# A change to a kernel

A Trainium2 kernel in Tile for eight cores. Each change is traced through the code before it is run; then its result is given, and at the end why.

## The inputs

From the reference program:

~~~python
kernel_name = 'mk_metaformer_d2_conv_nchw128_f904db'
~~~

The reference program's inputs, by name, type and shape, before any split over the cores:

~~~text
x: bfloat16 [32, 128, 32, 32]
L0_conv_gamma: bfloat16 [128]
L0_conv_beta: bfloat16 [128]
L0_conv_w_in: bfloat16 [256, 128]
L0_conv_b_in: bfloat16 [256]
L0_conv_w_ih: bfloat16 [512, 256]
L0_conv_b_ih: bfloat16 [512]
L0_conv_w_hh: bfloat16 [512, 512]
L0_conv_b_hh: bfloat16 [512]
L0_conv_w_out: bfloat16 [128, 512]
L0_conv_b_out: bfloat16 [128]
L0_ffn_router_w: bfloat16 [128, 8]
L0_ffn_router_b: bfloat16 [8]
L0_ffn_expert_w: bfloat16 [8, 128, 128]
L0_ffn_expert_b: bfloat16 [8, 128]
L1_conv_kernel: bfloat16 [128, 9, 1, 128]
L1_conv_bias: bfloat16 [128]
L1_ffn_W: bfloat16 [128, 128]
L1_ffn_V: bfloat16 [128, 128]
L1_ffn_gamma: bfloat16 [128]
L1_ffn_beta: bfloat16 [128]
~~~

## The kernel

This version passes the check below.

~~~python
from contextlib import ExitStack
import concourse.bass as bass
from concourse import mybir
from concourse.libnrt import PhysicalAddress, get_dma_mask_from_physical, logical_to_physical_core_id
from concourse.masks import make_identity
F32, F16, BF = mybir.dt.float32, mybir.dt.float16, mybir.dt.bfloat16
I32 = mybir.dt.int32
AF = mybir.ActivationFunctionType
ALU = mybir.AluOpType
AX = mybir.AxisListType
PSUM = bass.MemoryType.PSUM
GROUPS = [list(range(8))]
WARM = 28
WARM1 = 6
WARM_PE = 36
LATE = range(4, 8)
L, NC_ = 64, 64
TOL = 2.0 ** -7
SM = dict(gamma=0, beta=1, b_in=2, b_ih=4, b_hh=8, b_out=12, cb=13, g1=14, b1=15)
def input_shard_spec():
    return {"x": (("core_a", "core_b", "hbm"), None, None, None)}
def kernel(tc, ins, outs):
    nc = tc.nc
    mm, act, dve, pool = nc.tensor.matmul, nc.scalar.activation, nc.vector, nc.gpsimd
    out = outs[0]
    with tc.tile_pool(name="keep", bufs=1) as kp, tc.tile_pool(name="wk", bufs=2) as wk, \
            tc.tile_pool(name="pr", bufs=2, space=PSUM) as pr, tc.tile_pool(name="pw", bufs=4, space=PSUM) as pw:
        rnn_scope = ExitStack()
        rn = rnn_scope.enter_context(tc.tile_pool(name="rnn", bufs=1))
        dr = rnn_scope.enter_context(tc.tile_pool(name="dr", bufs=3, space=bass.MemoryType.DRAM))
        pre_scope = ExitStack()
        pre = pre_scope.enter_context(tc.tile_pool(name="pre", bufs=1))
        wide = [False, 0]
        def ps(long=False):
            if wide[0]:
                if long:
                    return pr.tile([128, 512], F32, name="accA")
                wide[1] += 1
                if wide[1] % 3 == 0:
                    return pr.tile([128, 512], F32, name="accB")
            return pw.tile([128, 512], F32, name="w")
        x_sb = kp.tile([128, 4096], BF, name="x_sb")
        for i in range(4):
            (nc.sync, nc.scalar)[i % 2].dma_start(out=x_sb[:, i * 1024:(i + 1) * 1024], in_=ins["x"][i].rearrange("c h w -> c (h w)"))
        idf = kp.tile([128, 128], F32, name="idf")
        make_identity(nc, idf[:])
        win_r = pre.tile([128, 2, 128], BF, name="win_r")
        nc.sync.dma_start(out=win_r[:], in_=ins["L0_conv_w_in"].rearrange("(m p) k -> p m k", p=128))
        wih_r = pre.tile([128, 4, 256], BF, name="wih_r")
        nc.scalar.dma_start(out=wih_r[:], in_=ins["L0_conv_w_ih"].rearrange("(m p) k -> p m k", p=128))
        wbig = pre.tile([128, 4, 512], BF, name="wbig")
        nc.sync.dma_start(out=wbig[:], in_=ins["L0_conv_w_hh"].rearrange("(m p) k -> p m k", p=128))
        smb = kp.tile([128, 16], BF, name="smb")
        for n_, (key, name, n) in enumerate((
                ("gamma", "L0_conv_gamma", 1), ("beta", "L0_conv_beta", 1), ("b_in", "L0_conv_b_in", 2),
                ("b_ih", "L0_conv_b_ih", 4), ("b_hh", "L0_conv_b_hh", 4), ("b_out", "L0_conv_b_out", 1),
                ("cb", "L1_conv_bias", 1), ("g1", "L1_ffn_gamma", 1), ("b1", "L1_ffn_beta", 1))):
            nc.sync.dma_start(out=smb[:, SM[key]:SM[key] + n], in_=ins[name].rearrange("(j p) -> p j", p=128))
        wout_r = kp.tile([128, 512], BF, name="wout_r")
        nc.sync.dma_start(out=wout_r[:], in_=ins["L0_conv_w_out"][:, :])
        rw = kp.tile([128, 8], BF, name="rw")
        nc.sync.dma_start(out=rw[:], in_=ins["L0_ffn_router_w"][:, :])
        rb1 = kp.tile([1, 8], BF, name="rb1")
        nc.sync.dma_start(out=rb1[:], in_=ins["L0_ffn_router_b"].rearrange("(o e) -> o e", o=1))
        ew = kp.tile([128, 8, 128], BF, name="ew")
        nc.sync.dma_start(out=ew[:], in_=ins["L0_ffn_expert_w"].rearrange("e d c -> d e c"))
        eb = kp.tile([128, 128], BF, name="eb")
        pool.memset(eb[:], 0.0)
        nc.sync.dma_start(out=eb[8:16, :], in_=ins["L0_ffn_expert_b"][:, :])
        ck = kp.tile([128, 9, 128], BF, name="ck")
        nc.sync.dma_start(out=ck[:], in_=ins["L1_conv_kernel"].rearrange("c k o d -> c (k o) d"))
        w1r = kp.tile([128, 128], BF, name="w1r")
        nc.sync.dma_start(out=w1r[:], in_=ins["L1_ffn_W"][:, :])
        v1r = kp.tile([128, 128], BF, name="v1r")
        nc.sync.dma_start(out=v1r[:], in_=ins["L1_ffn_V"][:, :])
        tch = kp.tile([128, 1], F32, name="tch")
        dve.memset(tch[:], 1.0)
        act(tch[:], tch[:], AF.Sqrt)
        one = kp.tile([128, 128], BF, name="one")
        dve.memset(one[:], 1.0)
        onef = kp.tile([128, 1], F32, name="onef")
        dve.memset(onef[:], 1.0)
        avg = kp.tile([128, 1], BF, name="avg")
        dve.memset(avg[:], 1.0 / 128)
        eps6 = kp.tile([128, 1], F32, name="eps6")
        dve.memset(eps6[:], 1e-6)
        nh = kp.tile([128, 32], F32, name="nh")
        dve.memset(nh[:], -0.5)
        idb = kp.tile([128, 128], BF, name="idb")
        idh = kp.tile([128, 128], F16, name="idh")
        cen = kp.tile([128, 128], BF, name="cen")
        dve.tensor_scalar(out=cen[:], in0=idf[:], scalar1=1.0 / 128, scalar2=None, op0=ALU.subtract)
        cenf = kp.tile([128, 128], F32, name="cenf")
        dve.tensor_scalar(out=cenf[:], in0=idf[:], scalar1=1.0 / 128, scalar2=None, op0=ALU.subtract)
        dve.tensor_copy(idb[:], idf[:])
        dve.tensor_copy(idh[:], idf[:])
        rbp = kp.tile([128, 4, 8], F32, name="rbp")
        for e in range(8):
            pool.memset(rbp[:, :, e:e + 1], -1e-6 * e)
        xg = rn.tile([128, 64, 4, 66], F16, name="xg")
        pool.memset(xg[:, :, :, 0:2], 0.0)
        gt = [kp.tile([128, 512], F16, name=f"gt{i}") for i in range(4)]
        for i in range(4):
            pool.memset(gt[i][:], 0.0)
        def center(xs, n, stat_rhs=None):
            pc = ps()
            mm(pc[:, 0:n], lhsT=cen[:], rhs=xs, start=True, stop=True)
            xc = wk.tile([128, 512], F16, name="xc", bufs=4)
            act(xc[:, 0:n], pc[:, 0:n], AF.Copy)
            yield 1
            sq = wk.tile([128, 512], BF, name="sq")
            act(sq[:, 0:n], pc[:, 0:n], AF.Square)
            yield 1
            pl = ps()
            plv = pl[:, 0:64].rearrange("p (j e) -> p j e", j=4)
            for j in range(n // 128):
                if stat_rhs is not None:
                    mm(plv[:, j, 0:8], lhsT=xc[:, j * 128:(j + 1) * 128], rhs=stat_rhs, start=True, stop=True)
                mm(plv[:, j, 8:9], lhsT=sq[:, j * 128:(j + 1) * 128], rhs=avg[:], start=True, stop=True)
            return xc, plv
        def rstd(plv, n, eps, dt):
            v = wk.tile([128, 4], F32, name="v4", bufs=4)
            j = n // 128
            act(v[:, 0:j], plv[:, 0:j, 8], AF.Copy, bias=eps)
            r = wk.tile([128, 4], dt, name="r4" + ("h" if dt == F16 else "f"), bufs=4)
            pool.tensor_tensor(out=r[:, 0:j], in0=v[:, 0:j], in1=nh[:, 0:j], op=ALU.pow)
            return r
        def spread(r, n=512, pr_=None):
            if pr_ is None:
                pr_ = ps()
            for j in range(n // 128):
                mm(pr_[:, j * 128:(j + 1) * 128], lhsT=r[:, j:j + 1].broadcast_to([128, 128]), rhs=idh[:], start=True, stop=True)
            return pr_
        ln0 = rn.tile([128, 64, 64], F16, name="ln0")
        sq0 = pre.tile([128, 8, 512], BF, name="sq0")
        r0 = kp.tile([128, 32], F16, name="r0")
        s0 = kp.tile([128, 32], F32, name="s0")
        bsum = kp.tile([128, 2, 8], F32, name="bsum")
        whh = kp.tile([128, 4, 512], BF, name="whh")
        wih = kp.tile([128, 2, 512], BF, name="wih")
        wou = kp.tile([128, 4, 128], BF, name="wou")
        win = kp.tile([128, 256], F32, name="win")
        wv1 = kp.tile([128, 2, 128], BF, name="wv1")
        w1T, v1T = wv1[:, 0, :], wv1[:, 1, :]
        pl0 = [pr.tile([128, 16], F32, name="accA"), pr.tile([128, 16], F32, name="accB")]
        dm = pr.tile([128, 128], F32, name="accB")
        def warm(k):
            for _ in range(k):
                mm(dm[:], lhsT=one[:], rhs=one[:], start=True, stop=True)
        def win_transpose():
            p = ps()
            for m in range(2):
                mm(p[:, m * 128:(m + 1) * 128], lhsT=win_r[:, m, :], rhs=idb[:], start=True, stop=True)
            dve.tensor_copy(win[:], p[:, 0:256])
        def transpose(w, k):
            p = ps()
            for m in range(4):
                mm(p[:, m * 128:(m + 1) * 128], lhsT=w[:, m, k * 128:(k + 1) * 128], rhs=idb[:], start=True, stop=True)
            return p
        def sqrts(h):
            sl = slice(16 * h, 16 * h + 16)
            act(s0[:, sl], pl0[h][:], AF.Sqrt, bias=eps6[:])
            with nc.allow_low_precision("fp16 is enough for a scale"):
                dve.reciprocal(out=r0[:, sl], in_=s0[:, sl])
        def variance(j):
            pc = ps()
            mm(pc[:], lhsT=cen[:], rhs=x_sb[:, j * 512:(j + 1) * 512], start=True, stop=True)
            act(sq0[:, j], pc[:], AF.Square)
        def varsum(j):
            for i in range(4):
                c = 4 * (j % 4) + i
                mm(pl0[j // 4][:, c:c + 1], lhsT=sq0[:, j, i * 128:(i + 1) * 128], rhs=avg[:], start=True, stop=True)
        def scale(j):
            pr_ = spread(r0[:, 4 * j:4 * j + 4])
            dve.scalar_tensor_tensor(out=ln0[:, :, 8 * j:8 * (j + 1)].rearrange("c p k -> c k p"),
                                     in0=pr_[:].rearrange("c (k p) -> c k p", p=64), scalar=1.0,
                                     in1=x_sb[:, j * 512:(j + 1) * 512].rearrange("c (k p) -> c k p", p=64),
                                     op0=ALU.mult, op1=ALU.mult, accum_out=bsum[:, 0, j:j + 1])
        def square(j):
            pc = ps()
            mm(pc[:], lhsT=cen[:], rhs=ln0[:, :, 8 * j:8 * j + 8], start=True, stop=True)
            jq = wk.tile([128, 512], BF, name="jk")
            act(jq[:], pc[:], AF.Square, accum_out=bsum[:, 1, j:j + 1])
        ENG = {mybir.EngineType.PE, mybir.EngineType.Activation, mybir.EngineType.DVE}
        order = ExitStack()
        order.enter_context(tc.manual_schedule(engines=ENG))
        warm(24)
        variance(0)
        variance(1)
        for j in range(2, 8):
            varsum(j - 2)
            variance(j)
            if j == 5:
                win_transpose()
                sqrts(0)
            warm(4)
        scale(0)
        scale(1)
        varsum(6)
        varsum(7)
        sqrts(1)
        for j in range(2, 8):
            scale(j)
            square(j - 2)
        square(6)
        square(7)
        psm = ps()
        mm(psm[:, 0:8], lhsT=cenf[:], rhs=bsum[:, 0, :], start=True, stop=True)
        part0 = kp.tile([128, 2], F32, name="part0")
        dve.tensor_reduce(out=part0[:, 0:1], in_=psm[:, 0:8], axis=AX.X, op=ALU.add)
        dve.tensor_reduce(out=part0[:, 1:2], in_=bsum[:, 1, :], axis=AX.X, op=ALU.add)
        sm = kp.tile([128, 16], F32, name="sm")
        dve.tensor_copy(sm[:], smb[:])
        bg = kp.tile([128, 4], F32, name="bg")
        dve.tensor_tensor(out=bg[:], in0=sm[:, 4:8], in1=sm[:, 8:12], op=ALU.add)
        for k in range(2):
            act(wih[:, k, :], transpose(wih_r, k)[:], AF.Copy)
        for k in range(2):
            act(whh[:, k, :], transpose(wbig, k)[:], AF.Copy)
        pw2 = transpose(wbig, 2)
        warm(24)
        act(tch[:], tch[:], AF.Tanh)
        def allreduce(part, tag, k=2):
            every = kp.tile([128, 8, k], F32, name="every" + tag)
            tot = kp.tile([128, k], F32, name="tot" + tag)
            with tc.collective(replica_groups=GROUPS, shared_outs=[every[:]], sems=1) as cc:
                (recv,) = cc.sems
                inc = cc.remote_dma_broadcast_einops(every[:], part[:], remote_sem=recv, repeat="R p f -> S p R f")
                cc.wait_inc(recv, inc, acquire=[every[:]])
            dve.tensor_reduce(out=tot[:], in_=every[:].rearrange("p r f -> p f r"), axis=AX.X, op=ALU.add)
            return tot
        def bn_affine(s1, s2, g, b, tag, now=None):
            mv = kp.tile([128, 6], F32, name="mv" + tag)
            n = 1.0 / 32768
            dve.scalar_tensor_tensor(out=mv[:, 2:3], in0=s1, scalar=n * n, in1=s1, op0=ALU.mult, op1=ALU.mult)
            dve.scalar_tensor_tensor(out=mv[:, 2:3], in0=s2, scalar=n, in1=mv[:, 2:3], op0=ALU.mult, op1=ALU.subtract)
            dve.tensor_scalar(out=mv[:, 2:3], in0=mv[:, 2:3], scalar1=0.0, scalar2=1e-5, op0=ALU.max, op1=ALU.add)
            pool.tensor_tensor(out=mv[:, 1:2], in0=mv[:, 2:3], in1=nh[:, 0:1], op=ALU.pow)
            if now:
                now(mv[:, 1:2])
            dve.tensor_scalar(out=mv[:, 4:5], in0=s1, scalar1=-n, scalar2=None, op0=ALU.mult)
            dve.tensor_tensor(out=mv[:, 3:4], in0=mv[:, 1:2], in1=g, op=ALU.mult)
            dve.scalar_tensor_tensor(out=mv[:, 5:6], in0=mv[:, 4:5], scalar=mv[:, 3:4], in1=b, op0=ALU.mult, op1=ALU.add)
            return mv[:, 3:4], mv[:, 5:6]
        wg = kp.tile([128, 256], F32, name="wg")
        dve.tensor_scalar(out=wg[:], in0=win[:], scalar1=sm[:, 0:1], scalar2=None, op0=ALU.mult)
        tot0 = allreduce(part0, "0")
        wa = kp.tile([128, 256], F16, name="wa")
        wz = kp.tile([128, 256], F16, name="wz")
        def weights0(r):
            dve.tensor_copy(whh[:, 2, :], pw2[:])
            dve.tensor_scalar(out=wa[:], in0=wg[:], scalar1=r, scalar2=None, op0=ALU.mult)
            pz0 = ps()
            mm(pz0[:, 0:256], lhsT=cen[:], rhs=wa[:], start=True, stop=True)
            act(wz[:, 0:128], pz0[:, 0:128], AF.Copy)
            act(wz[:, 128:256], pz0[:, 128:256], AF.Copy)
        a0, c0 = bn_affine(tot0[:, 0:1], tot0[:, 1:2], sm[:, 0:1], sm[:, 1:2], "0", weights0)
        pb = ps()
        for m in range(2):
            mm(pb[:, m:m + 1], lhsT=win[:, m * 128:(m + 1) * 128], rhs=c0, start=True, stop=True)
        bz = kp.tile([128, 2], F32, name="bz")
        dve.tensor_tensor(out=bz[:], in0=pb[:, 0:2], in1=sm[:, 2:4], op=ALU.add)
        dve.tensor_copy(whh[:, 3, :], transpose(wbig, 3)[:])
        def misc():
            p = ps()
            for k in range(4):
                mm(p[:, k * 128:(k + 1) * 128], lhsT=wout_r[:, k * 128:(k + 1) * 128], rhs=idb[:], start=True, stop=True)
            dve.tensor_copy(wou[:].rearrange("p a b -> p (a b)"), p[:])
            yield 1
            p = ps()
            mm(p[:, 256:384], lhsT=w1r[:], rhs=idb[:], start=True, stop=True)
            mm(p[:, 384:512], lhsT=v1r[:], rhs=idb[:], start=True, stop=True)
            dve.tensor_copy(wv1[:].rearrange("p a b -> p (a b)"), p[:, 256:512])
            yield 1
            prb = ps()
            mm(prb[:, 0:8], lhsT=one[0:1, :], rhs=rb1[:], start=True, stop=True)
            dve.tensor_tensor(out=rbp[:], in0=rbp[:], in1=prb[:, None, 0:8].broadcast_to([128, 4, 8]), op=ALU.add)
            yield 1
            pvv = ps()
            mm(pvv[:, 0:128], lhsT=v1r[:], rhs=v1r[:], start=True, stop=True)
            vab = wk.tile([128, 128], F32, name="vab")
            vrs = kp.tile([128, 1], F32, name="vrs")
            act(vab[:], pvv[:, 0:128], AF.Abs, accum_out=vrs[:])
            dve.tensor_scalar(out=bad[:, 0:1], in0=vrs[:], scalar1=1.21, scalar2=None, op0=ALU.is_gt)
        flg = kp.tile([1, 1], I32, name="flg")
        bad = kp.tile([128, 2], F32, name="bad")
        order.close()
        pre_scope.close()
        rn2 = rnn_scope.enter_context(tc.tile_pool(name="rnn2", bufs=1, reuse_waits="tile"))
        HA = rn2.tile([128, L, 2, NC_], F16, name="HA")
        HB = rn2.tile([128, L, 2, NC_], F16, name="HB")
        t2 = kp.tile([128, L, NC_], F16, name="t2")
        ln = kp.tile([128, L, NC_], F16, name="ln")
        order = ExitStack()
        order.enter_context(tc.manual_schedule(engines=ENG))
        hwA = [kp.tile([128, 2, NC_], F16, name=f"hwA{i}") for i in range(2)]
        hwB = [kp.tile([128, 2, NC_], F16, name=f"hwB{i}") for i in range(2)]
        def gates(p0, np_):
            n = 64 * np_
            inp = wk.tile([128, 2, 512], F16, name="inp")
            for m in range(2):
                pz = ps()
                mm(pz[:, 0:n], lhsT=wz[:, m * 128:(m + 1) * 128], rhs=ln0[:, p0:p0 + np_, :], start=True, stop=True)
                th = wk.tile([128, 512], F32, name="th")
                act(th[:, 0:n], pz[:, 0:n], AF.Tanh, bias=bz[:, m:m + 1])
                dve.scalar_tensor_tensor(out=inp[:, m, 0:n], in0=pz[:, 0:n], scalar=bz[:, m:m + 1], in1=th[:, 0:n],
                                         op0=ALU.add, op1=ALU.subtract)
                yield m + 1
            for m in range(4):
                pg = ps()
                for k in range(2):
                    mm(pg[:, 0:n], lhsT=wih[:, k, m * 128:(m + 1) * 128], rhs=inp[:, k, 0:n], start=k == 0, stop=k == 1)
                dst = xg[:, p0:p0 + np_, m, 2:66]
                src = pg[:, 0:n].rearrange("c (p k) -> c p k", p=np_)
                if m % 2 == 0:
                    act(dst, src, AF.Identity, bias=bg[:, m:m + 1])
                else:
                    dve.tensor_scalar(out=dst, in0=src, scalar1=bg[:, m:m + 1], scalar2=None, op0=ALU.add)
                if m % 2:
                    yield 1
        def step(p, shift, hin, hout):
            o = 1 if shift else 2
            g = xg[:, p, :, o:o + NC_]
            if hin is None:
                act(hout[0], g[:, 0:2, :], AF.Tanh)
                act(hout[1], g[:, 2:4, :], AF.Tanh)
                return
            acc = [pr.tile([128, 2, NC_], F32, name="accA"), pr.tile([128, 2, NC_], F32, name="accB")]
            for s in range(2):
                mm(acc[s][:], lhsT=idh[:], rhs=g[:, 2 * s:2 * s + 2, :], start=True, stop=False, skip_group_check=True)
            def w(k, m, last=False):
                mm(acc[m // 2][:, m % 2, :], lhsT=whh[:, k, m * 128:(m + 1) * 128], rhs=hin[k // 2][:, k % 2, :],
                   start=False, stop=last, skip_group_check=True)
            for k in range(2):
                for m in range(4):
                    w(k, m)
            for s in range(2):
                for k in (2, 3):
                    for m in (2 * s, 2 * s + 1):
                        w(k, m, k == 3)
                act(hout[s], acc[s][:], AF.Tanh)
        def post(p0, np_, by_dma, ig):
            P = slice(p0, p0 + np_)
            n, nj = 64 * np_, np_ // 2
            po = ps()
            for k in range(4):
                h = (HA if k < 2 else HB)[:, P, k % 2, :]
                mm(po[:, 0:n], lhsT=wou[:, k, :], rhs=h, start=k == 0, stop=k == 3)
                if k == 1:
                    yield 1
            t = wk.tile([128, 512], F16, name="t", bufs=4)
            dve.scalar_tensor_tensor(out=t[:, 0:n].rearrange("c (p k) -> c p k", p=np_), in0=po[:, 0:n].rearrange("c (p k) -> c p k", p=np_),
                                     scalar=sm[:, 12:13], in1=x_sb[:].rearrange("c (k p) -> c p k", p=L)[:, P, :],
                                     op0=ALU.add, op1=ALU.add)
            yield 2
            xc, plv = yield from center(t[:, 0:n], n, rw[:])
            rs = rstd(plv, n, 1e-5, F32)
            yield 2
            J = slice(0, nj)
            lg = wk.tile([128, 4, 8], F32, name="lg")
            dve.tensor_tensor(out=lg[:, J], in0=plv[:, J, 0:8], in1=rs[:, J, None].broadcast_to([128, nj, 8]), op=ALU.mult)
            dve.tensor_tensor(out=lg[:, J], in0=lg[:, J], in1=rbp[:, J], op=ALU.add)
            m8 = wk.tile([128, 4, 8], F32, name="m8")
            for j in range(nj):
                dve.max(m8[:, j, :], lg[:, j, :])
            s2 = wk.tile([128, 4, 1], F32, name="s2")
            dve.tensor_tensor(out=s2[:, J], in0=m8[:, J, 0:1], in1=m8[:, J, 1:2], op=ALU.add)
            u = wk.tile([128, 4, 8], F32, name="u")
            dve.scalar_tensor_tensor(out=u[:, J], in0=lg[:, J], scalar=2.0, in1=s2[:, J].broadcast_to([128, nj, 8]), op0=ALU.mult, op1=ALU.subtract)
            mk = wk.tile([128, 4, 8], F32, name="mk")
            dve.tensor_tensor(out=mk[:, J], in0=lg[:, J], in1=m8[:, J, 1:2].broadcast_to([128, nj, 8]), op=ALU.is_ge)
            mr = wk.tile([128, 4, 8], F32, name="mr")
            dve.tensor_tensor(out=mr[:, J], in0=mk[:, J], in1=rs[:, J, None].broadcast_to([128, nj, 8]), op=ALU.mult)
            yield 2
            act(u[:, J], u[:, J], AF.Sigmoid)
            gg = wk.tile([128, 4, 16], F16, name="gg", bufs=3)
            dve.tensor_tensor(out=gg[:, J, 0:8], in0=mr[:, J], in1=u[:, J], op=ALU.mult)
            dve.tensor_tensor(out=gg[:, J, 8:16], in0=mk[:, J], in1=u[:, J], op=ALU.mult)
            yield 2
            g16 = gt[ig]
            pt = ps()
            for j in range(nj):
                mm(pt[0:16, j * 128:(j + 1) * 128], lhsT=gg[:, j, :], rhs=idh[:], start=True, stop=True)
            act(g16[0:16, 0:n], pt[0:16, 0:n], AF.Copy)
            ga = wk.tile([128, 8, 512], F16, name="ga")
            for k, e in enumerate(by_dma):
                (nc.sync, nc.gpsimd)[k % 4 == 3].dma_start(out=ga[:, e, 0:n], in_=g16[e:e + 1, None, 0:n].broadcast_to([1, 128, n]))
            if len(by_dma) == 8:
                yield 4
            pes = [wk.tile([128, 512], F16, name=f"pe{e}") for e in range(8)]
            def experts(py, es, first=False):
                if first:
                    mm(py[:, 0:n], lhsT=eb[:], rhs=g16[:, 0:n], start=True, stop=False)
                for e in es:
                    mm(py[:, 0:n], lhsT=ew[:, e, :], rhs=pes[e][:, 0:n], start=False, stop=e == 7)
            py = None
            for e in range(0, 8, 2):
                pgs = []
                for e_ in (e, e + 1):
                    if e_ in by_dma:
                        g_ = ga[:, e_, 0:n]
                    else:
                        pg = ps()
                        for j in range(nj):
                            mm(pg[:, j * 128:(j + 1) * 128], lhsT=gg[:, j, e_:e_ + 1].broadcast_to([128, 128]), rhs=idh[:],
                               start=True, stop=True)
                        g_ = pg[:, 0:n]
                        if e_ % 2:
                            act(ga[:, e_, 0:n], g_, AF.Copy)
                            g_ = ga[:, e_, 0:n]
                    pgs.append(g_)
                for e_, g_ in zip((e, e + 1), pgs):
                    dve.tensor_tensor(out=pes[e_][:, 0:n], in0=g_, in1=xc[:, 0:n], op=ALU.mult)
                yield 1
                if e == 2:
                    py = ps(True)
                if e >= 2:
                    experts(py, (e - 2, e - 1), e == 2)
            experts(py, (6, 7))
            t2b = t2[:, P, :].rearrange("c p k -> c (p k)")
            dve.tensor_tensor(out=t2b, in0=py[:, 0:n], in1=t[:, 0:n], op=ALU.add)
            yield 2
            xc2, plv2 = yield from center(t2b, n)
            r2 = rstd(plv2, n, 1e-6, F16)
            yield 2
            pr2 = spread(r2, n)
            dve.tensor_tensor(out=ln[:, P, :].rearrange("c p k -> c (p k)"), in0=pr2[:, 0:n], in1=xc2[:, 0:n], op=ALU.mult)
        BLOCKS = {8: (0, 0), 16: (8, 1), 24: (16, 2), 32: (24, 3), 40: (32, 0), 48: (40, 1), 56: (48, 2), 60: (56, 3), 64: (60, 0)}
        slots = {}
        def run(gen, slot, at_most=None):
            slots.setdefault(slot, []).append(gen)
        def flush(slot):
            for gen in slots.pop(slot, ()):
                wait = next(gen, -1)
                if wait != -1:
                    run(gen, slot + (wait or 1))
        def zero_first(h):
            dve.memset(h.rearrange("p a (i k) -> p a i k", k=16)[:, :, :, 0:1], 0.0)
        g = gates(36, 2)
        next(g), next(g)
        warm(16)
        for _ in g:
            pass
        def first():
            for p0, np_, wait in ((38, 2, 0), (40, 4, 1), (44, 4, 2)):
                g = gates(p0, np_)
                next(g), next(g)
                yield wait
                next(g)
                if wait:
                    yield 1
                next(g)
                if p0 != 40:
                    yield 1
        f = first()
        next(f)
        run(f, 0)
        for p0, np_, at in ((48, 8, 6), (56, 8, 10), (0, 8, 14), (8, 8, 18), (16, 8, 23), (24, 8, 28), (32, 4, 34)):
            run(gates(p0, np_), at)
        run(misc(), 15)
        hin = None
        for i in range(WARM):
            hout = (hwA[i % 2][:], hwB[i % 2][:])
            step(L - WARM + i, True, hin, hout)
            hin = hout
            flush(i)
        h0 = (kp.tile([128, 2, NC_], F16, name="h0A"), kp.tile([128, 2, NC_], F16, name="h0B"))
        for s in range(2):
            dve.tensor_copy(h0[s][:], hin[s])
            zero_first(h0[s][:])
        guess = hin
        hin = (h0[0][:], h0[1][:])
        for p_ in range(L):
            hout = (HA[:, p_, :, :], HB[:, p_, :, :])
            step(p_, False, hin, hout)
            hin = hout
            if p_ + 1 in BLOCKS:
                b = BLOCKS[p_ + 1]
                run(post(b[0], p_ + 1 - b[0], range(8) if b[0] < 56 else LATE, b[1]), WARM + p_)
            if p_ < L - 1:
                flush(WARM + p_)
        order.close()
        wide[0] = True
        for i in range(WARM + L - 1, max(slots) + 60):
            flush(i)
        assert not slots
        wide[0] = False
        cbr = kp.tile([128, 128], BF, name="cbr")
        pool.memset(cbr[:], 0.0)
        nc.sync.dma_start(out=cbr[0:1, :], in_=ins["L1_conv_bias"].rearrange("(o c) -> o c", o=1))
        cin = [[kp.tile([128, 2, 40], BF, name=f"cin{g}{i}") for i in range(2)] for g in range(2)]
        for g in range(2):
            for i in range(2):
                pool.memset(cin[g][i][:], 0.0)
        x2 = kp.tile([128, 4, 1024], F16, name="x2")
        wxp = kp.tile([128, 4, 8 + 1024], F16, name="wxp")
        pool.memset(wxp[:, :, 0:8], 0.0)
        TAILS = {3: (0, 4), 7: (4, 4), 11: (8, 4), 15: (12, 4), 19: (16, 4), 23: (20, 4), **{r: (r - 1, 2) for r in (25, 27, 29, 31)}}
        w1s = kp.tile([128, len(TAILS)], F32, name="w1s")
        w2s = kp.tile([128, len(TAILS)], F32, name="w2s")
        def row(a, g, r):
            i = slice(2 * g, 2 * g + 2) if g is not None else slice(0, 4)
            return a[:, 32 * (r % 2):32 * (r % 2) + 32, :].rearrange("c p (i k) -> c i k p", k=16)[:, i, r // 2, :]
        ended = [0]
        xls = []
        def tail(r, nr, ib):
            n, last = 128 * nr, r >= 28
            pc = ps()
            mm(pc[:, 0:n], lhsT=cen[:], rhs=x2[:, :, r * 32:(r + nr) * 32], start=True, stop=True)
            xc = wk.tile([128, 512], F16, name="xc", bufs=4)
            sq = wk.tile([128, 512], BF, name="sq")
            if last:
                act(sq[:, 0:n], pc[:, 0:n], AF.Square)
                dve.tensor_copy(xc[:, 0:n], pc[:, 0:n])
            else:
                act(xc[:, 0:n], pc[:, 0:n], AF.Copy)
                yield 1
                act(sq[:, 0:n], pc[:, 0:n], AF.Square)
            yield 2
            pl = ps()[:, 0:64] if nr == 4 else pc[:, 256:320]
            plv = pl.rearrange("p (j e) -> p j e", j=4)
            for j in range(nr):
                mm(plv[:, j, 8:9], lhsT=sq[:, j * 128:(j + 1) * 128], rhs=avg[:], start=True, stop=True)
            rs = rstd(plv, n, 1e-5, F16)
            yield 3
            pr_ = spread(rs, n, None if nr == 4 else pc)
            yield 1
            xl = wk.tile([128, 512], F16, name="xl", bufs=5)
            xls.append(xl)
            for h in range(0, n, 256):
                dve.tensor_tensor(out=xl[:, h:h + 256], in0=pr_[:, h:h + 256], in1=xc[:, h:h + 256], op=ALU.mult)
                yield 1
            yield 1
            ended[0] += ended[0] > 0
            pq = pr.tile([128, 512], F32, name=("accA", "accB")[ended[0] % 2]) if ended[0] else ps()
            mm(pq[:, 0:n], lhsT=w1T, rhs=xl[:, 0:n], start=True, stop=True)
            wx, pqv = wxp[:, :, 8 + r * 32:8 + (r + nr) * 32], pq[:, 0:n].rearrange("c (i t) -> c i t", i=4)
            if r >= 16:
                dve.tensor_scalar(out=wx, in0=pqv, scalar1=1.0, scalar2=0.0, op0=ALU.mult, op1=ALU.add, accum_out=w1s[:, ib:ib + 1])
            else:
                act(wx, pqv, AF.Copy, accum_out=w1s[:, ib:ib + 1])
            yield 1
            jk = wk.tile([128, 512], BF, name="jk")
            act(jk[:, 0:n], pq[:, 0:n], AF.Square, accum_out=w2s[:, ib:ib + 1])
        def conv():
            with tc.manual_schedule(engines=ENG):
                for g in range(2):
                    dve.tensor_copy(cin[g][0][:, :, 4:36], row(ln, g, 0))
                for r in range(32):
                    pcv = [pr.tile([128, 2, 32], F32, name="accA" if g == 0 else "accB") for g in range(2)]
                    y = wk.tile([128, 4, 32], F16, name="y", bufs=6)
                    for g in range(2):
                        mm(pcv[g][:], lhsT=cbr[:], rhs=one[:, 0:64], start=True, stop=False)
                        for k in range(9):
                            mm(pcv[g][:], lhsT=ck[:, k, :], rhs=cin[g][r % 2][:, :, k:k + 32], start=False, stop=k == 8)
                        if r < 31:
                            dve.scalar_tensor_tensor(out=cin[g][(r + 1) % 2][:, :, 4:36], in0=pcv[g][:], scalar=0.0,
                                                     in1=row(ln, g, r + 1), op0=ALU.max, op1=ALU.add)
                        act(y[:, 2 * g:2 * g + 2, :], pcv[g][:], AF.Relu)
                    pool.tensor_tensor(out=x2[:, :, r * 32:(r + 1) * 32], in0=row(t2, None, r), in1=y[:], op=ALU.add)
                    if r in TAILS:
                        run(tail(*TAILS[r], list(TAILS).index(r)), r + (r < 30) + (r < 28))
                    if r < 31:
                        flush(r)
            ended[0] = 1
            for r in range(31, max(slots) + 20):
                flush(r)
            assert not slots
        slots = {}
        conv()
        df = kp.tile([128, 2, 2, NC_ - 1], F16, name="df")
        vm = kp.tile([128, 1], F32, name="vm")
        for s in range(2):
            dve.tensor_tensor(out=df[:, s], in0=guess[s][:, :, 1:NC_], in1=hin[s][:, :, 0:NC_ - 1], op=ALU.subtract)
        dve.tensor_reduce(out=vm[:], in_=df[:].rearrange("p a b c -> p (a b c)"), axis=AX.X, op=ALU.max, apply_absolute_value=True)
        dve.tensor_scalar(out=bad[:, 1:2], in0=vm[:], scalar1=TOL, scalar2=None, op0=ALU.is_le)
        dve.tensor_scalar(out=bad[:, 1:2], in0=bad[:, 1:2], scalar1=0.5, scalar2=None, op0=ALU.is_lt)
        ys = [kp.tile([128, 128], F16, name=f"ys{i}") for i in range(4)]
        for i in range(4):
            pool.memset(ys[i][:], 0.0)
        yw = [[kp.tile([128, 128], F16, name=f"yw{i}{j}") for j in range(2)] for i in range(4)]
        def vin(i, p, shift):
            o = (0 if shift else 8) + p
            pa = pr.tile([128, 128], F32, name="accA" if i == 0 else "accB") if i < 2 else ps()[:, 0:128]
            mm(pa[:], lhsT=idh[:], rhs=wxp[:, i, o:o + 1017:8], start=True, stop=False)
            return pa
        def vstep(pa, yin, yout):
            mm(pa[:], lhsT=v1T, rhs=yin, start=False, stop=True)
            act(yout, pa[:], AF.Sigmoid)
        def chain(i, ym, outb):
            cur = ys[i][:]
            steps = [(p, True) for p in range(8 - WARM1, 8)] + [(p, False) for p in range(8)]
            pa = vin(i, *steps[0])
            yield
            for n_, (p, shift) in enumerate(steps):
                y = yw[i][p % 2][:] if shift else ym[i][:, p, :]
                vstep(pa, cur, y)
                cur = y
                if p == 7 and shift:
                    dve.memset(cur[:, 0:1], 0.0)
                yield
                if n_ + 1 < len(steps):
                    pa = vin(i, *steps[n_ + 1])
                if not shift:
                    dve.tensor_tensor(out=outb[i][:, p::8], in0=x2[:, i, p::8], in1=cur, op=ALU.add)
                yield
        def norm1(tag):
            part1 = kp.tile([128, 3], F32, name="part1" + tag)
            dve.tensor_reduce(out=part1[:, 0:1], in_=w1s[:], axis=AX.X, op=ALU.add)
            dve.tensor_reduce(out=part1[:, 1:2], in_=w2s[:], axis=AX.X, op=ALU.add)
            dve.tensor_tensor(out=part1[:, 2:3], in0=bad[:, 0:1], in1=bad[:, 1:2], op=ALU.add)
            tot1 = allreduce(part1, "1" + tag, 3)
            a1, c1 = bn_affine(tot1[:, 0:1], tot1[:, 1:2], sm[:, 14:15], sm[:, 15:16], "1" + tag)
            for i in range(4):
                dve.tensor_scalar(out=wxp[:, i, 8:], in0=wxp[:, i, 8:], scalar1=a1, scalar2=c1, op0=ALU.mult, op1=ALU.add)
            return tot1
        dst = out.rearrange("(r i) c h w -> i c r (h w)", i=4)
        rnn_scope.close()
        with tc.tile_pool(name="l1", bufs=1) as l1:
            tot1 = norm1("")
            ym = [l1.tile([128, 8, 128], F16, name=f"ym{i}") for i in range(4)]
            outb = [l1.tile([128, 1024], BF, name=f"outb{i}") for i in range(4)]
            with tc.manual_schedule(engines={mybir.EngineType.PE, mybir.EngineType.Activation}):
                chains = [chain(i, ym, outb) for i in range(4)]
                pd = ps()
                for _ in range(WARM_PE):
                    mm(pd[:, 0:128], lhsT=w1T, rhs=xls[-1][:, 0:128], start=True, stop=True)
                next(chains[0]), next(chains[1])
                n_ = 0
                while chains:
                    at = chains[:2] + (chains[2 + n_ % 2:3 + n_ % 2] if n_ else [])
                    if n_ in (1, 2):
                        next(at[-1])
                    n_ += 1
                    for half in range(2):
                        for c_ in at:
                            if next(c_, -1) == -1 and c_ in chains:
                                chains.remove(c_)
                pf = ps()
                mm(pf[0:1, 0:1], lhsT=tot1[:, 2:3], rhs=onef[:], start=True, stop=True)
            dve.tensor_scalar(out=flg[:], in0=pf[0:1, 0:1], scalar1=0.5, scalar2=None, op0=ALU.is_gt)
            order = ExitStack()
            order.enter_context(tc.manual_schedule(engines={mybir.EngineType.SP, mybir.EngineType.Pool}))
            ev = [l1.tile([128, 7, 1024], BF, name=f"ev{i}") for i in range(4)]
            hear = l1.tile([128, 8, 2], F32, name="hear")
            pieces = [(i, p, p + n_) for i, n_ in ((0, 32), (1, 64), (2, 64), (3, 64)) for p in range(0, 128, n_)]
            pieces[2:4] = [(0, 64, 128)]
            nsem = len(pieces)
            with tc.collective(replica_groups=GROUPS, shared_outs=[e_[:] for e_ in ev] + [hear[:]], sems=nsem + 1) as cc:
                inc = cc.remote_dma_broadcast_einops(hear[:], bad[:], remote_sem=cc.sems[nsem], repeat="R p f -> S p R f")
                for arm in tc.SwitchCoreId([mybir.EngineType.Pool, mybir.EngineType.SP], n=128):
                    me, chip = arm.logical % 8, arm.logical - arm.logical % 8
                    cores = [PhysicalAddress.from_phys(logical_to_physical_core_id(chip + r, 0)) for r in range(8)]
                    masks = [get_dma_mask_from_physical(c_.phys, cores[0].phys) if r else 0 for r, c_ in enumerate(cores)]
                    if me:
                        for k, (i, p, q_) in enumerate(pieces):
                            cc.remote_dma(ev[i][p:q_, me - 1, :], outb[i][p:q_, :], remote_sem=cc.sems[k], pid=cores[0].pnc,
                                          routing_id=cores[0].rid, dma_engine_mask=masks[me])
                    else:
                        cc.wait_entry_barrier(synchronizes=[])
                        for k, (i, p, q_) in enumerate(pieces):
                            for o in {0: (0, 1), 5: (2, 3)}.get(k, ()):
                                (nc.sync, nc.gpsimd)[o % 2].dma_start(out=dst[o][:, 0, :], in_=outb[o][:])
                            cc.wait_inc(cc.sems[k], sum(m_.bit_count() for m_ in masks), acquire=[ev[i][p:q_]])
                            nc.sync.dma_start(out=dst[i][p:q_, 1:8, :], in_=ev[i][p:q_])
                cc.wait_inc(cc.sems[nsem], inc, acquire=[hear[:]])
        redo = nc.values_load(flg[:], min_val=0, max_val=1)
        order.close()
        with tc.If(redo > 0, preferred_fallthrough_block=False):
            with tc.tile_pool(name="fb", bufs=1) as fb:
                xg = fb.tile([128, 64, 4, 66], F16, name="xg2")
                pool.memset(xg[:, :, :, 0:2], 0.0)
                ln0 = fb.tile([128, 64, 64], F16, name="ln02")
                HA = fb.tile([128, L, 2, NC_], F16, name="HA2")
                HB = fb.tile([128, L, 2, NC_], F16, name="HB2")
                for j in range(8):
                    scale(j)
                for q_ in range(8):
                    for _ in gates(8 * q_, 8):
                        pass
                for s_ in range(2):
                    dve.memset((HA, HB)[s_][:, L - 1, :, :], 0.0)
                with tc.For_i(0, 16, 1):
                    for s_ in range(2):
                        dve.tensor_copy(h0[s_][:, :, 1:NC_], (HA, HB)[s_][:, L - 1, :, 0:NC_ - 1])
                        zero_first(h0[s_][:])
                    cur = (h0[0][:], h0[1][:])
                    for p_ in range(L):
                        ho = (HA[:, p_, :, :], HB[:, p_, :, :])
                        step(p_, False, cur, ho)
                        cur = ho
                for b in range(8):
                    for _ in post(8 * b, 8, (), b % 4):
                        pass
                conv()
            norm1("f")
            with tc.tile_pool(name="l1f", bufs=1) as l1:
                ym = [l1.tile([128, 8, 128], F16, name="ymf")] * 4
                outb = [l1.tile([128, 1024], BF, name=f"outbf{i}") for i in range(4)]
                ev = [l1.tile([128, 8, 1024], BF, name=f"evf{i}") for i in range(4)]
                for i in range(4):
                    with tc.For_i(0, 127, 1):
                        cur = ys[i][:]
                        for p_ in range(8):
                            vstep(vin(i, p_, False), cur, ym[i][:, p_, :])
                            cur = ym[i][:, p_, :]
                        dve.tensor_copy(ys[i][:, 1:128], ym[i][:, 7, 0:127])
                    dve.tensor_copy(yw[i][0][:, 1:128], ym[i][:, 7 - WARM1, 0:127])
                    dve.memset(yw[i][0][:, 0:1], 0.0)
                    dve.tensor_copy(ys[i][:], yw[i][0][:])
                    for _ in chain(i, ym, outb):
                        pass
                with tc.collective(replica_groups=GROUPS, shared_outs=[e_[:] for e_ in ev], sems=4) as cc:
                    incs = [cc.remote_dma_broadcast_einops(ev[i][:], outb[i][:], remote_sem=cc.sems[i], repeat="R p f -> S p R f")
                            for i in range(4)]
                    for i in range(4):
                        cc.wait_inc(cc.sems[i], incs[i], acquire=[ev[i][:]])
                for i in range(4):
                    nc.sync.dma_start(out=dst[i], in_=ev[i][:])
~~~

## The check

Each version is built for the chip and then run in the instruction-level simulator with its race detector on. The run must end, and the outputs must be finite and agree with the reference within bounds. A version can fail by a data race, a semaphore race, a deadlock, NaN or inf, wrong values, a read of memory that it has not written, or a refusal by the build. The simulator fills memory that was never written with NaN and refuses most reads of bytes that still belong to an earlier tile. Tile gives a tile its slot at its first write; tiles of one tag take their slots in the order in which the code first writes them, while other ready work may be reordered; a deadlock over slots is found when the kernel is built.

## Change 1, to the kernel above

~~~diff
--- before.py
+++ after.py
@@ -503,9 +503,12 @@
             return a[:, 32 * (r % 2):32 * (r % 2) + 32, :].rearrange("c p (i k) -> c i k p", k=16)[:, i, r // 2, :]
         ended = [0]
         xls = []
+        def free():
+            ended[0] += ended[0] > 0
+            return pr.tile([128, 512], F32, name=("accA", "accB")[ended[0] % 2]) if ended[0] else ps()
         def tail(r, nr, ib):
             n, last = 128 * nr, r >= 28
-            pc = ps()
+            pc = free()
             mm(pc[:, 0:n], lhsT=cen[:], rhs=x2[:, :, r * 32:(r + nr) * 32], start=True, stop=True)
             xc = wk.tile([128, 512], F16, name="xc", bufs=4)
             sq = wk.tile([128, 512], BF, name="sq")
@@ -531,8 +534,7 @@
                 dve.tensor_tensor(out=xl[:, h:h + 256], in0=pr_[:, h:h + 256], in1=xc[:, h:h + 256], op=ALU.mult)
                 yield 1
             yield 1
-            ended[0] += ended[0] > 0
-            pq = pr.tile([128, 512], F32, name=("accA", "accB")[ended[0] % 2]) if ended[0] else ps()
+            pq = free()
             mm(pq[:, 0:n], lhsT=w1T, rhs=xl[:, 0:n], start=True, stop=True)
             wx, pqv = wxp[:, :, 8 + r * 32:8 + (r + nr) * 32], pq[:, 0:n].rearrange("c (i t) -> c i t", i=4)
             if r >= 16:
~~~

### Trace

1. Hunk one adds `free()`, which bumps `ended[0]` when it is nonzero and returns a `pr` tile tagged `accA` or `accB`, else `ps()`. It also turns `pc = ps()` in `tail` into `pc = free()`. Hunk two replaces the inline choice of `pq` by `free()`. Touched: PSUM tags `accA`/`accB` (2 slots each, one 2 KiB bank a slot), tag `w` (4 slots), and the counter `ended`. Shapes and dtypes stay.

2. Operands and space. `pc` remains [128,512] F32, one bank; `pc[:, 256:320]` and the spread over columns 0:256 still fit. The tags already carry 512-wide tiles, so PSUM stays at 2+2+4 = 8 banks. TensorE writes it, ScalarE and VectorE read it: legal.

3. First `conv()`. `ended[0]` is 0 through all 32 rows, so `free()` gives `ps()`. A tail keyed r starts at slot `r + (r < 30) + (r < 28)`: 3→5, 15→17, 19→21, 23→25, 25→27, 27→29, 29→30, 31→31. After the rows `ended[0] = 1`. Slot 31 first issues the `pq` of tail 19 (count 2, `accA`), then the `pc` of tail 31 (3, `accB`).

4. Can the drain run out of slots? Tail 31 (`last`) uses its `pc` at slots 31, 33, 36, 37. The later `pq` calls are tail 23 at 35 (4, A), tail 25 at 36 (5, B), tails 29 and 27 at 38 (6 and 7, A and B), tail 31 at 39 (8, A). On `accB` at most `pc` of 31 and `pq` of 25 overlap, both finished in code order by slot 37, before count 7. On `accA`, `pq` of 29 and 31 overlap at 39: two slots suffice. The drain closes, with `ended[0]` left at 8.

5. Is `ended` reset before another use? `conv()` is called again under `with tc.If(redo > 0, ...)`. That body is traced at build whatever `redo` is. `conv()` only assigns `ended[0] = 1` after its row loop, so the second call enters with 8, and every `pc` now comes from `accA`/`accB` while the rows take their `pcv` from those same tags. Before the change only the short-lived `pq` did so.

6. Early rows of the second call. Tail 3 takes `pc` at slot 5 (9, B), live to slot 6 through `act(sq...)`. Row 6's `pcv` uses the other B slot, and row 5's is released by its Relu and VectorE read. One remaining slot is enough for the rows. Counts then go: tail 7 `pc` 10, tail 11 `pc` 11, tail 3 `pq` 12, tail 15 `pc` 13, tail 7 `pq` 14, tail 19 `pc` 15, tail 11 `pq` 16, tail 23 `pc` 17. Each lasts one row step, so these pass.

7. Late rows. Tails 25 onward have `nr` 2, so `pl = ... else pc[:, 256:320]` and `spread(rs, n, None if nr == 4 else pc)` keep `pc` alive until the multiply into `xl`. Tail 25 runs at slots 27, 28, 30, 33, 34; tail 27 at 29, 30, 32, 35, 36. At slot 27, tail 25 was queued during row 25, before tail 15 was re-queued by flush 26. Thus `pc` of 25 is count 18 (`accA`), `pq` of 15 is 19 (`accB`), and at slot 29 `pc` of 27 is 20 (`accA`).

8. Row 30 then asks for `accA` for `pcv[0]`. Both slots are held: by `pc` of tail 25, whose statistics matmuls come at flush 30, and by `pc` of tail 27, whose Square is also at flush 30. Flush 30 follows row 30's matmuls in code, inside `tc.manual_schedule(engines=ENG)` with PE and Activation in it. Could PE issue the tail 25 matmuls first? The manual order fixes them behind row 30's first matmul, which waits for a slot released only after them: a cycle.

9. Is the parity essential? Tail 25's `pc` and tail 27's `pc` are two counts apart, so they share a tag for any starting count. The cycle falls on `accA` or `accB` alike.

10. Other places. `pq` in the first pass and the later `vin` tiles release in code order; the `xl`, `xc`, `sq` tags are unchanged. PSUM accesses remain ordered by tile dependencies, so no bank conflict precedes this. The only fault found is the slot cycle in the fallback's `conv()`, certain on every schedule and met while building, before any run. The forecast is a deadlock over slots.

Verdict before the run: it deadlocks (chance of passing: 4 in 100).

### Result

The version deadlocked.

~~~text
concourse.bass_interp.DeadlockException: Deadlock detected!
Tile accA_10639 (needed by I-10642, InstMatmult from kernel.py::555) is waiting for a slot of tag 'accA' (without tag= or offset=, a tile's tag is its name) of pool 'pr' (bufs=2); all of that tag's slots are held by accA_10555, accA_10633.
If the tiles on a line above must be live at the same time, raise bufs= for their tag or give some of them another tag.
Core 0, ins I-10643, InstMatmult from kernel.py::557 deadlocked waiting for instruction I-10642, InstMatmult from kernel.py::555 to start in instruction I-10643
Core 0, ins I-10644, InstMatmult from kernel.py::557 deadlocked waiting for instruction I-10643, InstMatmult from kernel.py::557 to start in instruction I-10644
Core 0, ins I-10645, InstMatmult from kernel.py::557 deadlocked waiting for instruction I-10644, InstMatmult from kernel.py::557 to start in instruction I-10645
Core 0, ins I-10652, InstTensorScalarPtr from kernel.py::559 deadlocked waiting for instruction I-106
~~~

## Trying a fix

Steps 5 to 9 found this cycle: line 555 is row 30's `cbr` matmul, waiting for accA_10639; accA_10555 and accA_10633 are likely the `pc` of tails 25 and 27. The second `conv()` inherits `ended[0]` at 8, so it must start again from zero.

~~~diff
--- before.py
+++ after.py
@@ -546,4 +546,5 @@
             act(jk[:, 0:n], pq[:, 0:n], AF.Square, accum_out=w2s[:, ib:ib + 1])
         def conv():
+            ended[0] = 0
             with tc.manual_schedule(engines=ENG):
                 for g in range(2):
~~~

With the counter at zero, `free()` returns `ps()` during the rows of both calls, and only `pcv` takes `accA` and `accB` there. The drain still uses them for `pc` and `pq`. The fallback's pattern of slots then equals the first call's, whose drain holds at most two tiles on each of `accA` and `accB`. What is new is that the fallback's rows put `pq` on the four `w` slots too, as the first call already does. A hidden second fault is the small remaining risk. Chance of passing: 93 in 100.

The patched version passed the check.

The patch cures the fault: with the counter reset, the fallback's `conv()` is built without the cycle, and the version passes the check; it was not run on a chip. Nothing printed shows whether the check took the fallback arm, but the fault was one of the build, which orders that arm in any case. In that call's rows `pc` and `pq` come from `ps()`, so `accA` and `accB` are given up to `pcv` there. The drain keeps what the change set out to do, and no waits are added by hand. The code shows no other place to mend.

## Why change 1 failed

The deciding rule, from message and code: a tag whose slots are all held gives none until a holder is released, and the fixed order puts the release later. The original kernel also entered the second call with a nonzero counter; `pc = ps()` protected it, since besides `pcv` only the short-lived `pq` used these tags there.

On a chip. The build stops while the instructions are being ordered, so no program exists and nothing reaches a chip.

The trace in hindsight. Steps 5, 7 and 8 decided it: the counter left at 8, the counts 18 and 20 on `accA`, and row 30's request. Recounting gives the same slots and holders. The 78 ids between the two holders match the code between the starts of tails 25 and 27: 8 ids in flush 27, 28 for row 28, 14 in flush 28, 28 for row 29.

Step 9 is too wide: "they share a tag for any starting count" fails for 0, where `free()` returns `ps()`. That value is what the patched version restores. The failure on `accB` with the other parity is not run.

The patched version settles that the first-call drain, the `w` tag and the other places of step 10 hold in the check.

To carry over. When a helper picks a pool tag from a mutable counter, follow that counter into every later call of the same code, fallback arms included. Then compare each tile's lifetime with that tag's slots under the manual order.
